# A change to a kernel

A Trainium2 kernel in raw Bass. Each change is traced through the code before it is run; then its result is given, and at the end why.

## The inputs

From the reference program:

~~~python
kernel_name = 'mk_adj_preln_d4_adj_r2_98d958'
~~~

The reference program's inputs, by name, type and shape:

~~~text
x: float32 [5120, 64]
adj: float32 [5120, 5120]
L0_gnn_W_u: float32 [64, 64]
L0_gnn_diag_u: float32 [2048]
L0_gnn_par_u: float32 [2]
L0_gnn_W_i: float32 [64, 64]
L0_gnn_diag_i: float32 [3072]
L0_gnn_par_i: float32 [2]
L0_gnn_ln_gamma: float32 [64]
L0_gnn_ln_beta: float32 [64]
L2_gnn_weights: float32 [4, 64, 64]
L2_gnn_bias: float32 [64]
L3_gnn_W: float32 [64, 64]
L3_gnn_b: float32 [64]
~~~

## The kernel

This version passes the check below. Parts that the changes do not touch are left out, as marked.

~~~python
import concourse.bass as bass
from concourse import mybir
from contextlib import ExitStack
import numpy as np
F32 = mybir.dt.float32
ALU = mybir.AluOpType
ACT = mybir.ActivationFunctionType
AX = mybir.AxisListType
P = 128
N = 5120
D = 64
U = 2048
B = 512
# ... lines 14 to 24 stand in the diff
EPS = 1e-5
RD = SUB * D
class Chain:
    def __init__(self, eng, sem):
        self.eng, self.sem, self.n = eng, sem, 0
# ... lines 30 to 33 left out
WEIGH = [5, None, None, 4, None]
# ... lines 35 to 37 left out
class Plan:
    def __init__(self):
        self.tiles = []
        self.step_tile = []
        self.rows = []
# ... lines 43 to 49 left out
        turns = set()
        covered = {(0, m): set() for m in range(NB)}
        for p in range(PASSES):
# ... lines 53 to 63 left out
            for m, k in seq:
                while ready[p, k] > len(self.step_tile) or \
                        left[m] == 1 and WEIGH[p] and len(self.step_tile) + WEIGH[p] in turns:
                    self.step_tile.append(None)
                step, n = len(self.step_tile), len(self.tiles)
                diagonal = k == m and left[m] == 1 and m != order[-1]
                fed = step + READY[p] if diagonal and p + 1 < PASSES else ready.get((p + 1, k), 1 << 30)
                dual = p + 1 < PASSES and fed <= step + LAG
                self.step_tile.append(n)
                self.tiles.append((p, m, k, dual))
                self.first_own.setdefault((p, m), n)
                self.last_own[p, m] = n
                if dual:
                    covered[p + 1, m].add(k)
                    self.duals_in.setdefault(max(step, fed), []).append(n)
                left[m] -= 1
                if left[m] == 0:
                    if WEIGH[p]:
                        turns.add(step + WEIGH[p])
                    self.row_no[p, m] = len(self.rows)
                    self.end_step[p, m] = step
                    self.ended.setdefault(step, []).append(len(self.rows))
                    self.rows.append((p, m))
# ... lines 87 to 90 left out
        turns = sorted((self.end_step[p, m] + WEIGH[p], self.row_no[p, m]) for (p, m) in self.rows if WEIGH[p])
        self.weigh_no = {r: q for q, (_, r) in enumerate(turns)}
        self.own_no, self.dual_no, count = {}, {}, 0
        last_dual_step = {}
        for s, n in enumerate(self.step_tile):
            if n is not None:
                count += 1
                self.own_no[n] = count
            for n in self.duals_in.get(s, []):
                count += 1
                self.dual_no[n] = count
                p, m, k, _ = self.tiles[n]
# ... lines 103 to 107 left out
        events = sorted((self.end_step[p, m] + d, -d, self.row_no[p, m], j)
                        for (p, m) in self.rows for j, d in enumerate(MAKE[p]))
        self.made_no = {(r, j): i + 1 for i, (_, _, r, j) in enumerate(events)}
        self.part_saved_in = {}
        for i, row in enumerate(self.dual_rows):
# ... lines 113 to 115 left out
    def bank(self, r):
        i = r - NB * (PASSES - 1)
        return r % OWN_BANKS if i < 0 else [1, 2, 0, 3, 4][i % (OWN_BANKS + DUAL_BANKS)]
    def used_no(self, n):
        return self.dual_no.get(n, self.own_no[n])
    def rows_at(self, step, delay, *passes):
        return [r for r in self.ended.get(step - delay, []) if self.rows[r][0] in passes]
    def turns_at(self, step, delay=0):
        return [r for r, (p, m) in enumerate(self.rows) if WEIGH[p] and self.end_step[p, m] + WEIGH[p] == step - delay]
def gnn_stack(nc, x_d, adj_d, wu_d, du_d, pu_d, wi_d, di_d, pi_d, gam_d, bet_d, w2_d, b2_d, w3_d, b3_d, out_d):
    plan = Plan()
    ctx = ExitStack()
    with ctx:
        def sb(name, shape, dt=F32, stack=ctx):
# ... lines 130 to 142 stand in the diff
        total = sb("total", [P, NT])
        rstd = sb("rstd", [P, NT])
        minus_half = sb("minus_half", [P, NT])
        gam = sb("gam", [P, D])
        bet = sb("bet", [P, D])
        b2 = sb("b2", [P, D])
        b3 = sb("b3", [P, D])
        w_in = sb("w_in", [D, 2, D])
        w0 = sb("w0", [D, D])
        fold_weigh = sb("fold_weigh", [P, 3, 2 * D])
        w3 = sb("w3", [D, D])
# ... lines 154 to 178 stand in the diff
        stored = [sem(f"stored{s}") for s in range(STAGED)]
# ... lines 180 to 189 stand in the diff
        t_done = sem("t_done")
        t_copied = sem("t_copied")
        t_turned = sem("t_turned")
        t_ready = sem("t_ready")
# ... lines 194 to 199 left out
        ego_copied = sem("ego_copied")
# ... lines 201 to 208 left out
        rows_ready = sem("rows_ready")
# ... lines 210 to 213 left out
        x_ready = sem("x_ready")
        deg_ready = sem("deg_ready")
        dis_ready = sem("dis_ready")
        out_ready = sem("out_ready")
# ... lines 218 to 227 stand in the diff
        LN_START = [("start", m) for m in range(NB)]
        LN_H = [x for i in range(NB + 3) for x in ((("h", i),) if i < NB else ()) + ((("x", i - 3),) if i >= 3 else ())]
        LN_PASS = [(p, m) for p, m in plan.rows if p in (0, 3)]
        LN_NO = {x: i for i, x in enumerate(LN_START + LN_H + LN_PASS)}
        CENTRED_NO = {x: i for i, x in enumerate([x for x in LN_START + LN_H + LN_PASS if x[0] != "h"])}
# ... lines 233 to 247 stand in the diff
            return v[:, :].unsqueeze(1).broadcast_to(row_shape)
# ... lines 249 to 320 stand in the diff
                    if m >= 1:
                        pe.wait_ge(ego_copied, m)
                    for a in range(SUB):
                        last = nc.tensor.transpose(ego_turning[:, a * P:(a + 1) * P], S[:, m * SUB + a, :], ident[:, :])
                    last.then_inc(ego_turned, 1)
# ... lines 326 to 332 stand in the diff
                    for a in range(SUB):
                        last = nc.tensor.matmul(ego_product[:, a, :], ego_t[r % 2][0:D, a * P:(a + 1) * P],
                                                w_in[:, 0 if r * B < U else 1, :], start=True, stop=True)
                    last.then_inc(ego_mult, 1)
# ... lines 337 to 354 stand in the diff
                if i < NB:
                    pe.wait_ge(h_added, TOTAL_TILES - NB + i + 1)
                    if i >= 2:
                        pe.wait_ge(squared, LN_NO["h", i - 2] + 1)
                    for a in range(SUB):
                        last = nc.tensor.matmul(aux[i % 2][:, a * D:(a + 1) * D], h_acc[:, i, a * P:(a + 1) * P],
                                                fold_centred[:, :], start=True, stop=True)
                    last.then_inc(h_rows, 1)
                if i == NB:
                    pe.wait_ge(squared, LN_NO["h", NB - 1] + 1)
# ... lines 365 to 394 stand in the diff
                else:
                    pe.wait_ge(rows_ready, features_made(plan.row_no[p - 1, k], len(MAKE[p - 1]) - 1))
            for s in range(N_STEPS):
                if NB - 1 + s < END_STAGES:
                    end_of_layer(NB - 1 + s)
                n = plan.step_tile[s]
                if n is not None:
                    p, m, k, dual = plan.tiles[n]
                    pe.wait_ge(whole_in[slot(n)], 16 * (n // SLOTS + 1))
                    features_wait(p, k)
                    first, last_one = plan.first_own[p, m] == n, plan.last_own[p, m] == n
                    number = NB * p + (m if p % 2 == 0 else NB - 1 - m)
                    if first:
                        before = [r for r in range(number) if plan.bank(r) == plan.bank(number)]
                        if before:
                            pe.wait_ge(y_saved, before[-1] + 1)
                        elif plan.bank(number) >= OWN_BANKS:
                            pe.wait_ge(part_saved, len(plan.dual_rows))
                    multiply(FEATURES[p][:, of(k)], whole[slot(n)], own_bank[plan.bank(number)], first, last_one) \
                        .then_inc(multiplied, 1)
                for r in plan.rows_at(s, 1, *range(PASSES)):
                    pe.wait_ge(y_saved, r + 1)
                    p = plan.rows[r][0]
# ... lines 418 to 421 left out
                    for a in range(SUB):
                        turned_y = y_sb[r % 2][:, a * P:(a + 1) * P]
                        if p in (1, 2, 3):
                            last = nc.tensor.matmul(y_wide[:, a, :], turned_y, fold_weigh[:, p - 1, :], start=True, stop=True)
                        else:
                            last = nc.tensor.transpose(y_wide[:, a, :], turned_y, ident[:, :])
                    last.then_inc(y_rows, 1)
                for r in plan.turns_at(s):
                    q, (p, m) = plan.weigh_no[r], plan.rows[r]
                    pe.wait_ge(rows_ready, features_made(r, 0))
                    if q >= 1:
                        pe.wait_ge(feat_copied, q)
                    for a in range(SUB):
                        last = nc.tensor.transpose(aux[1][0:D, a * P:(a + 1) * P], SOURCE[p][:, m * SUB + a, :], ident[:, :])
                    last.then_inc(feat_turned, 1)
                for r in plan.turns_at(s, 1):
                    q, (p, m) = plan.weigh_no[r], plan.rows[r]
# ... lines 439 to 443 left out
                    for a in range(SUB):
                        last = nc.tensor.matmul(weighed[:, a, :], feat_t[q % 2][:, a * P:(a + 1) * P], WEIGHTS[p][:, :],
                                                start=True, stop=True)
                    last.then_inc(feat_mult, 1)
                for n in plan.duals_in.get(s, []):
                    p, m, k, _ = plan.tiles[n]
# ... lines 450 to 452 left out
                    first, last_one = plan.first_dual[row] == n, plan.last_dual[row] == n
                    if first and i >= 2:
                        pe.wait_ge(part_saved, i - 1)
                    multiply(FEATURES[p + 1][:, of(k)], whole[slot(n)], dual_bank[i % 2], first, last_one) \
                        .then_inc(multiplied, 1)
        @block.scalar
        def _(act):
            def square(row, v, out):
                if row[0] == "h":
                    act.wait_ge(h_rows, row[1] + 1)
                else:
                    act.wait_ge(centred, CENTRED_NO[row] + 1)
                nc.scalar.activation(out, v, ACT.Square).then_inc(squared, 1)
            def copy_ego(m):
# ... lines 467 to 502 stand in the diff
                    nc.scalar.activation(E[:, of(i), :], aux_rows[i % 2], ACT.Copy)
                    if i >= 2:
                        act.wait_ge(var_ready, LN_NO["h", i - 2] + 1)
                    square(("h", i), aux_rows[i % 2], sq[i % 2][:, :, :])
                if 0 <= i - 3 < NB:
# ... lines 508 to 529 stand in the diff
                for i in plan.part_saved_in.get(s, []):
                    p, m = plan.dual_rows[i]
                    act.wait_ge(multiplied, plan.dual_no[plan.last_dual[p, m]])
# ... lines 533 to 539 stand in the diff
                    if q >= 2:
                        act.wait_ge(feat_mult, q - 1)
                    nc.scalar.activation(feat_t[q % 2][:, :], aux[1][0:D, :], ACT.Copy).then_inc(feat_copied, 1)
                for r in plan.rows_at(s, 4, 4):
                    p, m = plan.rows[r]
# ... lines 545 to 550 left out
        def _(dve):
            chain = Chain(dve, dve_step)
            stt = nc.vector.scalar_tensor_tensor
            def centre(row, v, m, out):
                chain.step(nc.vector.tensor_reduce(total[:, of(m)], v, AX.X, ALU.add))
                stt(out, over_features(total[:, of(m)]), -1.0 / D, v, ALU.mult, ALU.add).then_inc(centred, 1)
            def variance(row, squares, m):
                dve.wait_ge(squared, LN_NO[row] + 1)
                chain.step(nc.vector.tensor_reduce(rstd[:, of(m)], squares, AX.X, ALU.add))
                nc.vector.tensor_scalar(rstd[:, of(m)], rstd[:, of(m)], 1.0 / D, EPS, ALU.mult, ALU.add).then_inc(var_ready, 1)
            def relu_norm(row, c, m, out):
                dve.wait_ge(pow_ready, LN_NO[row] + 1)
                return stt(out, c, 0.0, over_features(rstd[:, of(m)]), ALU.max, ALU.mult)
            def sum_rows(g, m):
# ... lines 565 to 573 stand in the diff
                    variance(("start", i - 1), sq[(i - 1) % 2][:, :, :], i - 1)
                if 0 <= i - 2 < NB:
# ... lines 576 to 584 stand in the diff
                    m = i - 4
# ... lines 586 to 593 stand in the diff
                    ins = nc.vector.tensor_copy(h_acc[:, m, :], acc[m % 2][:, :])
                else:
                    ins = nc.vector.tensor_tensor(h_acc[:, m, :], acc[m % 2][:, :], h_acc[:, m, :], ALU.add)
                ins.then_inc(h_added, 1)
            def end_of_layer(i):
                if 0 <= i - 1 < NB:
                    variance(("h", i - 1), sq[(i - 1) % 2][:, :, :], i - 1)
                if 0 <= i - 2 < NB:
                    m = i - 2
# ... lines 603 to 609 stand in the diff
            def group(g, followed=True):
                for m in range(NB):
# ... lines 612 to 628 stand in the diff
                if NB - 1 + s < END_STAGES:
                    end_of_layer(NB - 1 + s)
                for r in plan.rows_at(s, MAKE[3][1], 3):
                    p, m = plan.rows[r]
                    dve.wait_ge(feat_mult, plan.weigh_no[r] + 1)
                    g = F[:, of(m), :]
                    nc.vector.tensor_tensor(g, weighed, over_nodes(b3), ALU.add).then_inc(mult_read, 1)
                    dve.wait_ge(mult_read, plan.weigh_no[r] + 1)
                    dve.wait_ge(dis_ready, 1)
# ... lines 638 to 644 stand in the diff
                    p, m = plan.rows[r]
                    if p == 0:
                        dve.wait_ge(feat_mult, plan.weigh_no[r] + 1)
                        nc.vector.tensor_tensor(X[:, of(m), :], weighed, X[:, of(m), :], ALU.add).then_inc(mult_read, 1)
# ... lines 649 to 655 stand in the diff
                for r in plan.rows_at(s, 2, *range(PASSES)):
                    p, m = plan.rows[r]
                    dve.wait_ge(y_rows, r + 1)
                    if p == 0:
                        x = X[:, of(m), :]
# ... lines 661 to 667 stand in the diff
                    elif p == 2:
                        v = E[:, of(m), :]
                        stt(v, y_part, 2.0, v, ALU.mult, ALU.subtract).then_inc(rows_ready, 1)
                        nc.vector.tensor_tensor(X[:, of(m), :], y_weighed, X[:, of(m), :], ALU.add).then_inc(y_read, 1)
# ... lines 672 to 681 stand in the diff
                        chain.step(stt(o, o, 0.0, over_features(dis[:, of(m)]), ALU.max, ALU.mult))
                        if i >= 2:
                            dve.wait_ge(out_stored[i % 2], 16 * (i // 2))
                        nc.vector.tensor_tensor(out_rows[i % 2][:, :, :], o, X[:, of(m), :], ALU.add).then_inc(out_ready, 1)
                for r in plan.rows_at(s, 1, *range(PASSES)):
                    p, m = plan.rows[r]
# ... lines 688 to 690 left out
                    if (p, m) in DUAL_NO:
                        dve.wait_ge(part_saved, DUAL_NO[p, m] + 1)
                        ins = nc.vector.tensor_tensor(y_sb[r % 2][:, :], own_bank[plan.bank(r)], part[:, m, :], ALU.add)
                    else:
                        ins = nc.vector.tensor_copy(y_sb[r % 2][:, :], own_bank[plan.bank(r)])
                    ins.then_inc(y_saved, 1)
        @block.gpsimd
        def _(pool):
# ... lines 699 to 701 left out
            chain.step(op.memset(ident[:, :], 0.0))
            chain.step(op.memset(fold[:, :], 0.0))
            op.affine_select(out=ident[:, :], in_=ident[:, :], compare_op=ALU.not_equal, fill=1.0, base=0,
                             pattern=[[-1, P]], channel_multiplier=1).then_inc(made, 1)
            op.affine_select(out=fold[:, :], in_=fold[:, :], compare_op=ALU.not_equal, fill=1.0, base=0,
                             pattern=[[-1, D]], channel_multiplier=1).then_inc(made, 1)
            pool.wait_ge(made, 2)
            op.affine_select(out=fold[:, :], in_=fold[:, :], compare_op=ALU.not_equal, fill=1.0, base=-D,
                             pattern=[[-1, D]], channel_multiplier=1).then_inc(made, 1)
            pool.wait_ge(made, 3)
            op.tensor_scalar(fold_centred[:, :], fold[:, :], -1.0 / D, None, ALU.add).then_inc(made, 1)
            def raise_variances(rows):
                for row in rows:
                    pool.wait_ge(var_ready, LN_NO[row] + 1)
                    v = rstd[:, of(row[1])]
                    op.tensor_tensor(v, v, minus_half[:, 0:SUB], ALU.pow).then_inc(pow_ready, 1)
# ... lines 718 to 720 left out
            chain.step(op.tensor_tensor(X[:, :, :], X[:, :, :], R[:, :, :], ALU.add))
            chain.step(op.tensor_tensor(X[:, :, :], X[:, :, :], bet[:, :].unsqueeze(1).broadcast_to([P, NT, D]), ALU.add))
            chain.step(op.tensor_copy(fold_weigh[:, :, 0:D], fold[:, :].unsqueeze(1).broadcast_to([P, 3, D])))
# ... lines 724 to 728 left out
            for row in LN_H:
                raise_variances([row])
                if row[0] == "h":
                    m = row[1]
                    e, x = E[:, of(m), :], X[:, of(m), :]
                    pool.wait_ge(pow_ready, LN_NO[row] + 1)
                    chain.step(op.tensor_tensor(e, e, over_features(rstd[:, of(m)]), ALU.mult))
                    chain.step(op.tensor_tensor(e, e, over_nodes(gam), ALU.mult))
                    op.tensor_tensor(x, x, e, ALU.add).then_inc(x_ready, 1)
            pool.wait_ge(deg_ready, 1)
            chain.step(op.tensor_scalar(dis[:, :], dis[:, :], 1.0, None, ALU.add))
            chain.step(op.tensor_scalar(diag[:, :], dis[:, :], 0.0, None, ALU.is_equal))
            chain.step(op.tensor_tensor(dis[:, :], dis[:, :], diag[:, :], ALU.add))
            chain.step(op.tensor_tensor(dis[:, :], dis[:, :], minus_half[:, :], ALU.pow))
            chain.step(op.tensor_scalar(diag[:, :], diag[:, :], -1.0, 1.0, ALU.mult, ALU.add))
            op.tensor_tensor(dis[:, :], dis[:, :], diag[:, :], ALU.mult).then_inc(dis_ready, 1)
# ... lines 745 to 762 left out
~~~

## The check

Each version is built for the chip and then run in the instruction-level simulator with its race detector on. The run must end, and the outputs must be finite and agree with the reference within bounds. A version can fail by a data race, a semaphore race, a deadlock, NaN or inf, wrong values, a read of memory that it has not written, or a refusal by the build. The simulator fills memory that was never written with NaN and refuses most reads of bytes that still belong to an earlier tile.

## Change 1, to the kernel above

~~~diff
--- before.py
+++ after.py
@@ -14,11 +14,19 @@
 SUB = B // P
 NB = N // B
 NT = N // P
-HALVES = 2
-HS = SUB // HALVES
+CHUNKS = 6
+GW = CHUNKS * P
+NG = -(-N // GW)
+CHUNKS_LAST = NT - (NG - 1) * CHUNKS
+TURN_BANKS = 3
+TURN_EARLY = {7: 0, 9: 1}
+SUMS_AHEAD = 4
+X_PARTS = [(0, 2), (2, 5), (5, 10)]
 PASSES = 5
-STAGED = 5
-SLOTS = STAGED + NB
+STAGED = 2
+EARLY_SLOTS = 2
+LATE_SLOTS = 3
+SLOTS = EARLY_SLOTS + NB + LATE_SLOTS
 LAG = 7
 OWN_BANKS = 3
 DUAL_BANKS = 2
@@ -130,13 +138,14 @@
             return stack.enter_context(nc.sbuf_tensor(name, shape, dt))
         def sem(name):
             return ctx.enter_context(nc.semaphore(name))
-        adj_t = nc.dram_tensor("adj_t", (NB, NB, P, SUB, B), F32, kind="Internal").ap()
-        whole = [sb(f"whole{s}", [P, SUB, B]) for s in range(STAGED)]
+        adj_t = nc.dram_tensor("adj_t", (NB, P, NG, CHUNKS * B), F32, kind="Internal").ap()
+        staged = sb("staged", [P, STAGED * CHUNKS * B])
         X = sb("X", [P, NT, D])
         E = sb("E", [P, NT, D])
         R = sb("R", [P, NT, D])
-        t_cur = sb("t_cur", [P, SUB, D])
-        deg_part = sb("deg_part", [P, NT, NB])
+        t_cur = sb("t_cur", [P, CHUNKS, D])
+        t_t = sb("t_t", [P, GW])
+        deg_part = sb("deg_part", [P, NT, NG])
         dis = sb("dis", [P, NT])
         diag = sb("diag", [P, NT])
         par = sb("par", [P, 4])
@@ -154,25 +163,35 @@
         ident = sb("ident", [P, P])
         fold = sb("fold", [P, D])
         fold_centred = sb("fold_centred", [P, D])
-        cen = [sb(f"cen{i}", [P, SUB, D]) for i in range(2)]
+        cen = [t_t[:, i * RD:(i + 1) * RD].rearrange("p (a d) -> p a d", d=D) for i in range(2)]
         sq = [sb(f"sq{i}", [P, SUB, D]) for i in range(2)]
         with ExitStack() as early:
-            raw = sb("raw", [P, NB, SUB, B], F32, early)
-            h_acc = sb("h_acc", [P, NB, B], F32, early)
-            S = sb("S", [P, NT, D], F32, early)
-            ego_t = [sb(f"ego_t{i}", [P, B], F32, early) for i in range(2)]
-        whole += [sb(f"whole{STAGED + j}", [P, SUB, B]) for j in range(NB)]
-        part = sb("part", [P, NB, B])
+            raw_flat = sb("raw", [P, NB * SUB * GW], F32, early)
+            h_flat = sb("h_acc", [P, NB * B], F32, early)
+        raw = raw_flat[:, :].rearrange("p (m a k) -> p m a k", m=NB, a=SUB)
+        raw_last = raw_flat[:, 0:NB * SUB * CHUNKS_LAST * P].rearrange("p (m a k) -> p m a k", m=NB, a=SUB)
+        h_acc = h_flat[:, :].rearrange("p (m n) -> p m n", m=NB)
+        S = h_flat[:, 0:NT * D].rearrange("p (t d) -> p t d", d=D)
+        ego_t = [h_flat[0:D, NT * D + i * B:NT * D + (i + 1) * B] for i in range(2)]
+        diag_rows = h_flat[0:NT, NT * D + 2 * B:NT * D + 2 * B + P]
+        over_last = [sb(f"over_last{j}", [P, SUB, B]) for j in range(NB)]
+        over_wide = [sb(f"over_wide{j}", [P, SUB, B]) for j in range(EARLY_SLOTS)]
         F = sb("F", [P, NT, D])
         y_sb = [sb(f"y_sb{i}", [P, B]) for i in range(2)]
         feat_t = [sb(f"feat_t{i}", [D, B]) for i in range(2)]
+        part = sb("part", [P, NB, B])
+        over_staged = [staged[:, j * SUB * B:(j + 1) * SUB * B].rearrange("p (a n) -> p a n", n=B)
+                       for j in range(LATE_SLOTS)]
+        whole = [w[:, :, :] for w in over_wide + over_last] + over_staged
         out_rows = sq
-        turned = [ctx.enter_context(nc.psum_tensor(f"turned{h}", [P, HS, B], F32)) for h in range(HALVES)]
+        turned = [ctx.enter_context(nc.psum_tensor(f"turned{i}", [P, B], F32)) for i in range(TURN_BANKS)]
         acc = [ctx.enter_context(nc.psum_tensor(f"acc{i}", [P, B], F32)) for i in range(2)]
-        aux = [ctx.enter_context(nc.psum_tensor(f"aux{i}", [P, B], F32)) for i in range(2)]
-        dual_bank = [turned[1][:, 0, :], turned[1][:, 1, :]]
-        own_bank = [acc[0][:, :], acc[1][:, :], turned[0][:, 0, :]] + dual_bank
-        weighed = turned[0][:, 1, 0:RD].rearrange("p (a d) -> p a d", d=D)
+        t_acc = ctx.enter_context(nc.psum_tensor("t_acc", [P, 2, B], F32))
+        t_rows = ctx.enter_context(nc.psum_tensor("t_rows", [P, B], F32))
+        aux = [t_acc[:, 0, :], t_rows[:, :]]
+        dual_bank = [turned[1][:, :], turned[2][:, :]]
+        own_bank = [acc[0][:, :], acc[1][:, :], turned[0][:, :]] + dual_bank
+        weighed = t_acc[:, 1, 0:RD].rearrange("p (a d) -> p a d", d=D)
         aux_rows = [a[:, 0:RD].rearrange("p (a d) -> p a d", d=D) for a in aux]
         raw_in = [sem(f"raw_in{s}") for s in range(NB)]
         whole_in = [sem(f"whole_in{s}") for s in range(SLOTS)]
@@ -180,10 +199,13 @@
         early_in = sem("early_in")
         late_in = sem("late_in")
         weights_ready = sem("weights_ready")
-        x_in = sem("x_in")
+        x_in = [sem(f"x_in{i}") for i in range(len(X_PARTS))]
+        diag_in = sem("diag_in")
+        diag_turned = sem("diag_turned")
+        diag_ready = sem("diag_ready")
         made = sem("made")
-        half_turned = sem("half_turned")
-        half_copied = sem("half_copied")
+        chunk_turned = sem("chunk_turned")
+        chunk_copied = sem("chunk_copied")
         used = sem("used")
         deg_summed = sem("deg_summed")
         h_added = sem("h_added")
@@ -218,10 +240,10 @@
         out_stored = [sem(f"out_stored{i}") for i in range(2)]
         dve_step = sem("dve_step")
         pool_step = sem("pool_step")
-        adj_v = adj_d.rearrange("(m a p) (g k) -> p m a g k", a=SUB, p=P, k=B)
+        adj_v = adj_d.rearrange("(m a p) k -> p m a k", a=SUB, p=P)
         x_v = x_d.rearrange("(t p) d -> p t d", p=P)
         out_v = out_d.rearrange("(m a p) d -> p m a d", a=SUB, p=P)
-        adj_t_v = adj_t.rearrange("m k p a n -> p m k (a n)")
+        adj_t_v = adj_t.rearrange("m p g n -> m p (g n)")
         WEIGHTS = {0: w0, 3: w3}
         SOURCE = {0: E, 3: R}
         FEATURES = [R, E, F, E, F]
@@ -233,15 +255,24 @@
         def features_made(r, j):
             return NB + plan.made_no[r, j]
         def slot(n):
-            return (STAGED + n) % SLOTS
+            return n % SLOTS
+        def chunks(g):
+            return CHUNKS_LAST if isinstance(g, int) and g == NG - 1 else CHUNKS
+        def chunk_no(g, m, c):
+            return g * (NB * CHUNKS) + (m * chunks(g) + c)
+        def raw_of(g, m):
+            return raw_last[:, m] if isinstance(g, int) and g == NG - 1 else raw[:, m]
+        def staged_of(m):
+            return staged[:, (m % STAGED) * CHUNKS * B:(m % STAGED + 1) * CHUNKS * B]
+        def stores_before(g, m):
+            return g * (16 * NB // STAGED) + 16 * (m // STAGED)
         def of(m):
             return slice(m * SUB, (m + 1) * SUB)
         row_shape = [P, SUB, D]
         y_wide = aux[0][:, :].rearrange("p (a c) -> p a c", c=2 * D)
         y_part, y_weighed = y_wide[:, :, 0:D], y_wide[:, :, D:2 * D]
-        ego_turning = turned[0][0:D, 0, :]
-        ego_product = turned[1][:, 0, 0:RD].rearrange("p (a d) -> p a d", d=D)
-        t_t = ego_t[0]
+        ego_turning = acc[0][0:D, :]
+        ego_product = acc[1][:, 0:RD].rearrange("p (a d) -> p a d", d=D)
         def over_features(v):
             return v.unsqueeze(2).broadcast_to(row_shape)
         def over_nodes(v):
@@ -249,72 +280,101 @@
         N_STEPS = plan.steps
         END_STAGES = NB + 7
         DUAL_NO = {row: i for i, row in enumerate(plan.dual_rows)}
-        TOTAL_TILES = NB * NB
+        TOTAL_TILES = NG * NB
         block = ctx.enter_context(nc.Block())
         @block.sync
         def _(sp):
-            sp.dma_start(X[:, :, :], x_v).then_inc(x_in, 16)
-            for dst, src in ((diag[:, 0:U // P], du_d.rearrange("(t p) -> p t", p=P)),
-                             (diag[:, U // P:NT], di_d.rearrange("(t p) -> p t", p=P)),
-                             (par[:, 0:2], pu_d.partition_broadcast(P)), (par[:, 2:4], pi_d.partition_broadcast(P)),
-                             (w_in[:, 0, :], wu_d), (w_in[:, 1, :], wi_d)):
-                sp.dma_start(dst, src, allow_slow_non_contiguous=True).then_inc(early_in, 16)
-            for m in range(NB):
-                sp.dma_start(raw[:, m], adj_v[:, m, :, 0, :]).then_inc(raw_in[m], 16)
+            def load_x(i):
+                t = slice(X_PARTS[i][0] * SUB, X_PARTS[i][1] * SUB)
+                sp.dma_start(X[:, t, :], x_v[:, t, :]).then_inc(x_in[i], 16)
+            def load_first(m):
+                sp.dma_start(raw[:, m], adj_v[:, m, :, 0:GW]).then_inc(raw_in[m], 16)
+            load_x(0)
+            sp.dma_start(diag_rows[0:U // P, :], du_d.rearrange("(t p) -> t p", p=P)).then_inc(diag_in, 16)
+            sp.dma_start(diag_rows[U // P:NT, :], di_d.rearrange("(t p) -> t p", p=P)).then_inc(diag_in, 16)
+            sp.dma_start(w_in[:, 0, :], wu_d).then_inc(early_in, 16)
+            sp.dma_start(w_in[:, 1, :], wi_d).then_inc(early_in, 16)
+            load_x(1)
+            load_first(0)
+            load_x(2)
+            for m in range(1, NB):
+                load_first(m)
             def store(g, m):
-                sp.wait_ge(half_copied, g * (NB * 2) + (2 * m + 2))
-                src = whole[m % STAGED][:, :, :].rearrange("p a n -> p (a n)")
-                dst = adj_t_v[:, m, g] if isinstance(g, int) else \
-                    adj_t_v[:, m, bass.ds(g, 1), :].rearrange("p g n -> p (g n)")
-                sp.dma_start(dst, src).then_inc(stored[m % STAGED], 16)
+                sp.wait_ge(chunk_copied, chunk_no(g, m, chunks(g)))
+                width = chunks(g) * B
+                dst = adj_t[m, :, g, 0:width] if isinstance(g, int) else \
+                    adj_t[m, :, bass.ds(g, 1), :].rearrange("p g n -> p (g n)")
+                sp.dma_start(dst, staged_of(m)[:, 0:width]).then_inc(stored[m % STAGED], 16)
             def load_next(g, m):
-                sp.wait_ge(half_turned, g * (NB * 2) + (2 * m + 2))
-                src = adj_v[:, m, :, g + 1, :] if isinstance(g, int) else \
-                    adj_v[:, m, :, bass.ds(g + 1, 1), :].rearrange("p a g k -> p a (g k)")
-                sp.dma_start(raw[:, m], src).then_inc(raw_in[m], 16)
+                sp.wait_ge(chunk_turned, chunk_no(g, m, chunks(g)))
+                sp.wait_ge(deg_summed, g * NB + (m + 1))
+                width = chunks(g + 1) * P if isinstance(g, int) else GW
+                src = adj_v[:, m, :, (g + 1) * GW:(g + 1) * GW + width] if isinstance(g, int) else \
+                    adj_v[:, m, :, bass.ds((g + 1) * GW, GW)]
+                sp.dma_start(raw_of(g + 1, m), src).then_inc(raw_in[m], 16)
             def load_turned(n):
                 p, m, k, dual = plan.tiles[n]
-                sp.dma_start(whole[slot(n)][:, :, :].rearrange("p a n -> p (a n)"), adj_t_v[:, m, k]) \
+                sp.dma_start(whole[slot(n)].rearrange("p a n -> p (a n)"), adj_t_v[m, :, k * SUB * B:(k + 1) * SUB * B]) \
                     .then_inc(whole_in[slot(n)], 16)
             def group(g):
                 for m in range(NB):
                     load_next(g, m)
                     store(g, m)
+            def first_load(n):
+                p, m, k, dual = plan.tiles[n]
+                g = ((k + 1) * SUB - 1) // CHUNKS
+                sp.wait_ge(stored[m % STAGED], stores_before(g, m) + 16)
+                load_turned(n)
             group(0)
-            with sp.Fori(1, NB - 1) as g:
+            with sp.Fori(1, NG - 2) as g:
                 group(g)
+            group(NG - 2)
+            for n in range(EARLY_SLOTS):
+                first_load(n)
             for j in range(NB):
-                store(NB - 1, j)
-                sp.wait_ge(half_turned, (NB - 1) * (NB * 2) + (2 * j + 2))
-                sp.wait_ge(deg_summed, (NB - 1) * NB + j + 1)
-                p, m, k, dual = plan.tiles[j]
-                sp.wait_ge(stored[m % STAGED], 16 * (2 * k + m // STAGED + 1))
-                load_turned(j)
+                store(NG - 1, j)
+                sp.wait_ge(chunk_turned, chunk_no(NG - 1, j, CHUNKS_LAST))
+                sp.wait_ge(deg_summed, (NG - 1) * NB + j + 1)
+                first_load(EARLY_SLOTS + j)
             for s in range(STAGED):
                 sp.wait_ge(stored[s], 16 * TOTAL_TILES // STAGED)
-            for n in range(NB, len(plan.tiles)):
-                if n < SLOTS:
-                    sp.wait_ge(used, TOTAL_TILES - SLOTS + n + 1)
-                else:
+            sp.wait_ge(used, TOTAL_TILES)
+            for n in range(EARLY_SLOTS + NB, len(plan.tiles)):
+                if n >= SLOTS:
                     sp.wait_ge(multiplied, plan.used_no(n - SLOTS))
                 load_turned(n)
         @block.tensor
         def _(pe):
-            def multiply(v, tile, bank, start, stop):
-                for i in range(SUB):
+            def multiply(v, tile, bank, start, stop, count=SUB):
+                for i in range(count):
                     half = slice((i % 2) * D, (i % 2 + 1) * D)
                     last = nc.tensor.matmul(bank[half, :], v[:, i, :], tile[:, i, :],
-                                            start=start and i < 2, stop=stop and i >= SUB - 2)
+                                            start=start and i < 2, stop=stop and i >= count - 2)
                 return last
             def products_for_t(g, m):
                 pe.wait_ge(raw_in[m], g * 16 + 16)
-                for a in range(SUB):
-                    half = slice((a % 2) * D, (a % 2 + 1) * D)
-                    last = nc.tensor.matmul(aux[0][half, :], E[:, m * SUB + a, :], raw[:, m, a, :],
-                                            start=(m == 0 and a < 2), stop=(m == NB - 1 and a >= SUB - 2))
+                columns = chunks(g) * P // 2
+                for pair in range(0, SUB, 2):
+                    for h in range(2):
+                        for a in (pair, pair + 1):
+                            half = slice((a % 2) * D, (a % 2 + 1) * D)
+                            last = nc.tensor.matmul(t_acc[half, h, 0:columns], E[:, m * SUB + a, :],
+                                                    raw_of(g, m)[:, a, h * columns:(h + 1) * columns],
+                                                    start=(m == 0 and a < 2), stop=(m == NB - 1 and a >= SUB - 2))
                 if m == NB - 1:
                     last.then_inc(t_done, 1)
+            def turn_chunk(g, m, c):
+                q = chunk_no(g, m, c)
+                if not isinstance(g, int) or q >= TURN_BANKS:
+                    pe.wait_ge(chunk_copied, q - (TURN_BANKS - 1))
+                bank = turned[(m * chunks(g) + c) % TURN_BANKS]
+                for a in range(SUB):
+                    last = nc.tensor.transpose(bank[:, a * P:(a + 1) * P], raw_of(g, m)[:, a, c * P:(c + 1) * P],
+                                               ident[:, :])
+                last.then_inc(chunk_turned, 1)
             pe.wait_ge(made, 4)
+            pe.wait_ge(diag_in, 16 * 2)
+            nc.tensor.transpose(t_rows[:, 0:NT], diag_rows, ident[0:NT, 0:NT]).then_inc(diag_turned, 1)
             for m in range(NB + 2):
                 if m < NB:
                     pe.wait_ge(ego_ready, m + 1)
@@ -326,7 +386,7 @@
                 if 1 <= m <= NB:
                     r = m - 1
                     if r == 0:
-                        pe.wait_ge(early_in, 16 * 6)
+                        pe.wait_ge(early_in, 16 * 4)
                     pe.wait_ge(ego_copied, r + 1)
                     if r >= 1:
                         pe.wait_ge(e_ready, r)
@@ -337,18 +397,13 @@
                 if m >= 2:
                     pe.wait_ge(e_ready, m - 1)
                     products_for_t(0, m - 2)
-            def turn_half(g, m, h):
-                if not (isinstance(g, int) and g * NB + m == 0):
-                    pe.wait_ge(half_copied, g * (NB * 2) + (2 * m + h - 1))
-                for b in range(HS):
-                    for a in range(SUB):
-                        last = nc.tensor.transpose(turned[h][:, b, a * P:(a + 1) * P],
-                                                   raw[:, m % NB, a, (h * HS + b) * P:(h * HS + b + 1) * P], ident[:, :])
-                last.then_inc(half_turned, 1)
+                if m in TURN_EARLY:
+                    for c in range(CHUNKS):
+                        turn_chunk(0, TURN_EARLY[m], c)
             def turn_t(g):
                 pe.wait_ge(t_copied, g + 1)
-                for b in range(SUB):
-                    last = nc.tensor.matmul(aux[1][:, b * D:(b + 1) * D], t_t[:, b * P:(b + 1) * P], fold[:, :],
+                for b in range(chunks(g)):
+                    last = nc.tensor.matmul(t_rows[:, b * D:(b + 1) * D], t_t[:, b * P:(b + 1) * P], fold[:, :],
                                             start=True, stop=True)
                 last.then_inc(t_turned, 1)
             def end_of_layer(i):
@@ -365,30 +420,33 @@
             def group(g, followed=True):
                 first = isinstance(g, int) and g == 0
                 for m in range(NB):
-                    if m + 1 < NB or followed:
-                        pe.wait_ge(deg_summed, g * NB + (m + 2))
-                        turn_half(g, m + 1, 0)
-                        if m == 0:
-                            turn_t(g)
-                        turn_half(g, m + 1, 1)
+                    following = (g, m + 1) if m + 1 < NB else (g + 1, 0)
+                    turns = (m + 1 < NB or followed) and not (first and m == 0)
+                    if turns:
+                        for c in range(TURN_BANKS):
+                            turn_chunk(*following, c)
+                    if m == 0:
+                        turn_t(g)
+                    if turns:
+                        for c in range(TURN_BANKS, chunks(following[0])):
+                            turn_chunk(*following, c)
                     if m == 0:
                         pe.wait_ge(t_ready, g + 1)
-                    pe.wait_ge(half_copied, g * (NB * 2) + (2 * m + 2))
+                    pe.wait_ge(chunk_copied, chunk_no(g, m, chunks(g)))
                     if not (first and m < 2):
                         pe.wait_ge(h_added, g * NB + (m - 1))
-                    multiply(t_cur, whole[m % STAGED], acc[m % 2][:, :], True, True).then_inc(used, 1)
+                    tile = staged_of(m).rearrange("p (a n) -> p a n", n=B)
+                    multiply(t_cur, tile, acc[m % 2][:, :], True, True, chunks(g)).then_inc(used, 1)
                     if followed:
                         products_for_t(g + 1, m)
                     elif m >= 1:
                         end_of_layer(m - 1)
             pe.wait_ge(e_ready, NB)
-            pe.wait_ge(deg_summed, 1)
-            for h in range(HALVES):
-                turn_half(0, 0, h)
             group(0)
-            with pe.Fori(1, NB - 1) as g:
+            with pe.Fori(1, NG - 2) as g:
                 group(g)
-            group(NB - 1, followed=False)
+            group(NG - 2)
+            group(NG - 1, followed=False)
             def features_wait(p, k):
                 if p == 0:
                     pe.wait_ge(rows_ready, k + 1)
@@ -467,36 +525,45 @@
                 act.wait_ge(ego_turned, m + 1)
                 if m >= 2:
                     act.wait_ge(ego_mult, m - 1)
-                nc.scalar.activation(ego_t[m % 2][0:D, :], ego_turning, ACT.Copy).then_inc(ego_copied, 1)
+                nc.scalar.activation(ego_t[m % 2], ego_turning, ACT.Copy).then_inc(ego_copied, 1)
+            def copy_turned(g, m, some):
+                for c in some:
+                    act.wait_ge(chunk_turned, chunk_no(g, m, c + 1))
+                    if c == 0 and not (isinstance(g, int) and g * NB + m < STAGED):
+                        act.wait_ge(stored[m % STAGED], stores_before(g, m))
+                        act.wait_ge(used, g * NB + (m - STAGED + 1))
+                    nc.scalar.activation(staged_of(m)[:, c * B:(c + 1) * B], turned[(m * chunks(g) + c) % TURN_BANKS][:, :],
+                                         ACT.Copy).then_inc(chunk_copied, 1)
+            for i, src in ((0, pu_d), (2, pi_d)):
+                act.dma_start(par[:, i:i + 2], src.partition_broadcast(P)).then_inc(early_in, 16)
+            act.wait_ge(diag_turned, 1)
+            nc.scalar.activation(diag[:, :], t_rows[:, 0:NT], ACT.Copy).then_inc(diag_ready, 1)
             for m in range(NB + 2):
                 if m < NB:
                     square(("start", m), R[:, of(m), :], sq[m % 2][:, :, :])
                 if m >= 2:
                     copy_ego(m - 2)
+                if m - 2 in TURN_EARLY:
+                    copy_turned(0, TURN_EARLY[m - 2], range(CHUNKS))
             w123_v = w2_d[1:4].rearrange("k i o -> i k o")
             for dst, src in ((w3[:, :], w3_d), (w0[:, :], w2_d[0]),
                              (fold_weigh[0:D, :, D:2 * D], w123_v), (fold_weigh[D:2 * D, :, D:2 * D], w123_v),
                              (gam[:, :], gam_d.partition_broadcast(P)), (bet[:, :], bet_d.partition_broadcast(P)),
                              (b2[:, :], b2_d.partition_broadcast(P)), (b3[:, :], b3_d.partition_broadcast(P))):
                 act.dma_start(dst, src).then_inc(late_in, 16)
-            def copy_turned(g, m):
-                for h in range(HALVES):
-                    act.wait_ge(half_turned, g * (NB * 2) + (2 * m + h + 1))
-                    if h == 0 and not (isinstance(g, int) and g * NB + m < STAGED):
-                        act.wait_ge(stored[m % STAGED], g * (16 * NB // STAGED) + 16 * (m // STAGED))
-                        act.wait_ge(used, g * NB + (m - STAGED + 1))
-                    nc.scalar.activation(whole[m % STAGED][:, h * HS:(h + 1) * HS, :], turned[h][:, :, :],
-                                         ACT.Copy).then_inc(half_copied, 1)
             def copy_t(g):
                 act.wait_ge(t_done, g + 1)
                 if not isinstance(g, int) or g > 0:
                     act.wait_ge(t_turned, g)
-                nc.scalar.activation(t_t[:, :], aux[0][:, :], ACT.Copy).then_inc(t_copied, 1)
+                columns = chunks(g) * P // 2
+                nc.scalar.activation(t_t[:, 0:2 * columns].rearrange("p (h k) -> p h k", h=2), t_acc[:, :, 0:columns],
+                                     ACT.Copy).then_inc(t_copied, 1)
             def take_t(g):
                 act.wait_ge(t_turned, g + 1)
                 if not isinstance(g, int) or g > 0:
                     act.wait_ge(used, g * NB)
-                nc.scalar.activation(t_cur[:, :, :], aux_rows[1], ACT.Copy).then_inc(t_ready, 1)
+                rows = t_rows[:, 0:chunks(g) * D].rearrange("p (a d) -> p a d", d=D)
+                nc.scalar.activation(t_cur[:, 0:chunks(g), :], rows, ACT.Copy).then_inc(t_ready, 1)
             def end_of_layer(i):
                 if i < NB:
                     act.wait_ge(h_rows, i + 1)
@@ -508,22 +575,27 @@
                     m = i - 3
                     if m >= 2:
                         act.wait_ge(var_ready, LN_NO["x", m - 2] + 1)
-                    square(("x", m), E[:, of(m), :], cen[m % 2][:, :, :])
+                    square(("x", m), E[:, of(m), :], cen[m % 2])
             def group(g, followed=True):
-                take_t(g)
-                for m in range(1, NB + 1):
-                    if m < NB or followed:
-                        copy_turned(g, m)
-                    if not followed and m >= 2:
-                        end_of_layer(m - 2)
+                for m in range(NB):
+                    following = (g, m + 1) if m + 1 < NB else (g + 1, 0)
+                    turns = (m + 1 < NB or followed) and not (isinstance(g, int) and g == 0 and m == 0)
+                    if turns:
+                        copy_turned(*following, range(TURN_BANKS))
+                    if m == 0:
+                        take_t(g)
+                    if turns:
+                        copy_turned(*following, range(TURN_BANKS, chunks(following[0])))
+                    if not followed and m >= 1:
+                        end_of_layer(m - 1)
                 if followed:
                     copy_t(g + 1)
             copy_t(0)
-            copy_turned(0, 0)
             group(0)
-            with act.Fori(1, NB - 1) as g:
+            with act.Fori(1, NG - 2) as g:
                 group(g)
-            group(NB - 1, followed=False)
+            group(NG - 2)
+            group(NG - 1, followed=False)
             for s in range(N_STEPS):
                 if NB - 1 + s < END_STAGES:
                     end_of_layer(NB - 1 + s)
@@ -533,7 +605,7 @@
                     act.wait_ge(y_saved, plan.row_no[p - 1, m] + 1)
                     nc.scalar.activation(part[:, m, :], dual_bank[i % 2], ACT.Copy).then_inc(part_saved, 1)
                 for r in plan.rows_at(s, NORM[0], 0) + plan.rows_at(s, NORM[3], 3):
-                    square(plan.rows[r], cen[r % 2][:, :, :], sq[r % 2][:, :, :])
+                    square(plan.rows[r], cen[r % 2], sq[r % 2][:, :, :])
                 for r in plan.turns_at(s, 2):
                     q = plan.weigh_no[r]
                     act.wait_ge(feat_turned, q + 1)
@@ -565,9 +637,11 @@
                 dve.wait_ge(raw_in[m], g * 16 + 16)
                 out = deg_part[:, of(m), g] if isinstance(g, int) else \
                     deg_part[:, of(m), bass.ds(g, 1)].rearrange("p a g -> p (a g)")
-                nc.vector.tensor_reduce(out, raw[:, m], AX.X, ALU.add).then_inc(deg_summed, 1)
-            dve.wait_ge(x_in, 16)
+                nc.vector.tensor_reduce(out, raw_of(g, m), AX.X, ALU.add).then_inc(deg_summed, 1)
             for i in range(NB + 4):
+                for j, (first, _) in enumerate(X_PARTS):
+                    if i == first:
+                        dve.wait_ge(x_in[j], 16)
                 if i < NB:
                     centre(("start", i), X[:, of(i), :], i, R[:, of(i), :])
                 if 0 <= i - 1 < NB:
@@ -576,9 +650,10 @@
                     m = i - 2
                     chain.step(relu_norm(("start", m), R[:, of(m), :], m, R[:, of(m), :]))
                     if m == 0:
-                        dve.wait_ge(early_in, 16 * 6)
+                        dve.wait_ge(early_in, 16 * 4)
                         chain.step(nc.vector.tensor_tensor(par[:, 0:1], par[:, 0:1], par[:, 1:2], ALU.mult))
                         chain.step(nc.vector.tensor_tensor(par[:, 2:3], par[:, 2:3], par[:, 3:4], ALU.mult))
+                        dve.wait_ge(diag_ready, 1)
                     nc.vector.tensor_tensor(S[:, of(m), :], R[:, of(m), :], over_features(diag[:, of(m)]),
                                             ALU.mult).then_inc(ego_ready, 1)
                 if 0 <= i - 4 < NB:
@@ -586,8 +661,8 @@
                     dve.wait_ge(ego_mult, m + 1)
                     stt(E[:, of(m), :], ego_product, par[:, 0:1] if m * B < U else par[:, 2:3], R[:, of(m), :],
                         ALU.mult, ALU.add).then_inc(e_ready, 1)
-                    if m < NB - 1:
-                        sum_rows(0, m)
+            for m in range(SUMS_AHEAD):
+                sum_rows(0, m)
             def add_h(g, m):
                 dve.wait_ge(used, g * NB + (m + 1))
                 if isinstance(g, int) and g == 0:
@@ -603,7 +678,7 @@
                     dve.wait_ge(x_ready, m + 1)
                     centre(("x", m), X[:, of(m), :], m, E[:, of(m), :])
                 if 0 <= i - 4 < NB:
-                    variance(("x", i - 4), cen[(i - 4) % 2][:, :, :], i - 4)
+                    variance(("x", i - 4), cen[(i - 4) % 2], i - 4)
                 if 0 <= i - 5 < NB:
                     m = i - 5
                     relu_norm(("x", m), E[:, of(m), :], m, R[:, of(m), :]).then_inc(rows_ready, 1)
@@ -612,17 +687,21 @@
                     if m == 0 and not (isinstance(g, int) and g == 0):
                         dve.wait_ge(h_added, g * NB)
                     add_h(g, m)
-                    if m == 0:
+                    if isinstance(g, int) and g == 0:
+                        if SUMS_AHEAD + m < NB:
+                            sum_rows(0, SUMS_AHEAD + m)
+                    elif m == 0:
                         sum_rows(g, NB - 1)
-                    elif followed:
+                    if followed and m >= 1:
                         sum_rows(g + 1, m - 1)
                     if not followed and m >= 1:
                         end_of_layer(m - 1)
             group(0)
-            with dve.Fori(1, NB - 1) as g:
+            with dve.Fori(1, NG - 2) as g:
                 group(g)
+            group(NG - 2)
             dve.wait_ge(late_in, 16 * 8)
-            group(NB - 1, followed=False)
+            group(NG - 1, followed=False)
             dve.wait_ge(deg_summed, TOTAL_TILES)
             nc.vector.tensor_reduce(dis[:, :], deg_part[:, :, :], AX.X, ALU.add).then_inc(deg_ready, 1)
             for s in range(N_STEPS):
@@ -638,7 +717,7 @@
                     nc.vector.tensor_tensor(g, g, over_features(dis[:, of(m)]), ALU.mult).then_inc(rows_ready, 1)
                 for r in plan.rows_at(s, MAKE[3][0], 3):
                     p, m = plan.rows[r]
-                    relu_norm((p, m), cen[r % 2][:, :, :], m, R[:, of(m), :]).then_inc(rows_ready, 1)
+                    relu_norm((p, m), cen[r % 2], m, R[:, of(m), :]).then_inc(rows_ready, 1)
                 for r in plan.rows_at(s, NORM[3], 3):
                     variance(plan.rows[r], sq[r % 2][:, :, :], plan.rows[r][1])
                 for r in plan.turns_at(s, 2):
@@ -649,7 +728,7 @@
                         dve.wait_ge(mult_read, plan.weigh_no[r] + 1)
                 for r in plan.rows_at(s, MAKE[0][0], 0):
                     p, m = plan.rows[r]
-                    relu_norm((p, m), cen[r % 2][:, :, :], m, E[:, of(m), :]).then_inc(rows_ready, 1)
+                    relu_norm((p, m), cen[r % 2], m, E[:, of(m), :]).then_inc(rows_ready, 1)
                     chain.step(nc.vector.tensor_tensor(X[:, of(m), :], X[:, of(m), :], over_nodes(b2), ALU.add))
                 for r in plan.rows_at(s, NORM[0], 0):
                     variance(plan.rows[r], sq[r % 2][:, :, :], plan.rows[r][1])
@@ -661,7 +740,7 @@
                         chain.step(nc.vector.tensor_tensor(x, y_part, x, ALU.add))
                         nc.vector.tensor_tensor(x, y_weighed, x, ALU.add).then_inc(y_read, 1)
                         dve.wait_ge(y_read, r + 1)
-                        centre((p, m), x, m, cen[r % 2][:, :, :])
+                        centre((p, m), x, m, cen[r % 2])
                     elif p == 1:
                         nc.vector.tensor_copy(F[:, of(m), :], y_part).then_inc(rows_ready, 1)
                         nc.vector.tensor_tensor(X[:, of(m), :], y_weighed, X[:, of(m), :], ALU.add).then_inc(y_read, 1)
@@ -672,10 +751,10 @@
                     elif p == 3:
                         nc.vector.tensor_tensor(X[:, of(m), :], y_weighed, X[:, of(m), :], ALU.add).then_inc(y_read, 1)
                         dve.wait_ge(y_read, r + 1)
-                        centre((p, m), X[:, of(m), :], m, cen[r % 2][:, :, :])
+                        centre((p, m), X[:, of(m), :], m, cen[r % 2])
                     else:
                         i = r - 4 * NB
-                        o = cen[r % 2][:, :, :]
+                        o = cen[r % 2]
                         chain.step(nc.vector.tensor_tensor(o, y_part, F[:, of(m), :], ALU.add))
                         nc.vector.tensor_tensor(o, y_weighed, o, ALU.add).then_inc(y_read, 1)
                         dve.wait_ge(y_read, r + 1)
~~~

### Trace

**Step 1. The hunks.**
- Constants: CHUNKS=6, GW=768, NG=7, CHUNKS_LAST=40-36=4, TURN_BANKS=3, SUMS_AHEAD=4, STAGED=2, SLOTS=2+10+3=15.
- SBUF: `staged` replaces five `whole` tiles; `raw` widens; `S`, `ego_t` and `diag_rows` move into `h_flat`; `cen` moves into `t_t`; the late tiles are re-laid.
- PSUM: three `turned` banks, two `acc`, two in `t_acc`, one `t_rows`.
- Semaphores: `x_in` becomes a list; `diag_in`, `diag_turned`, `diag_ready`, `chunk_turned` and `chunk_copied` are new.
- SP: first loads, `store`, `load_next`, `first_load`, later loads.
- PE: diag transpose, `products_for_t`, `turn_chunk`, early turns, `group`.
- Act: `copy_turned`, `copy_t`, `take_t`, parameter DMAs.
- DVE: `sum_rows` order changes, and `raw_of`, split x waits and `diag_ready` come in.

**Step 2. Space.** Persistent bytes per partition: staged 24576, X/E/R 30720, t_cur 1536, t_t 3072, deg_part 1120, dis and diag 320, par 16, total/rstd/minus_half 480, gam to b3 1024, w_in 512, w0 256, fold_weigh 1536, w3 256, ident/fold/fold_centred 1024, sq 2048. The sum is 68496. Early adds 122880+20480=143360, giving 211856, against about 208 KiB = 212992. Late is 98304+10240+4096+4096+20480=137216, which is smaller. It fits, narrowly. PSUM is 3+2+2+1=8 banks.

**Step 3. Diag.** du fills 16 rows and di 24, so `diag_rows` is [40,128]; PE waits `diag_in` 32 and `made` 4, and transposes into t_rows[:,0:40] with a 40x40 identity. Act copies and DVE waits `diag_ready`. `early_in` now has two increments from SP and two from Act, so 64 is the full count. Both are in order.

**Step 4. Turn banks.** Does a bank get overwritten before its copy? Chunk q waits `chunk_copied` >= q-2, so chunk q-3 is copied. Since 6 is a multiple of 3 and the last group starts at q=360, (m*chunks+c)%3 agrees with q%3. Early turning at PE m=7 needs Act's m=9 trip, which needs `ego_turned` 8 and `ego_mult` 6; PE has issued both before it turns. No cycle.

**Step 5. Staged and stores.** copy_turned(g,m) waits stored >= 80g+16(m//2) and used >= 10g+m-1, which are exactly store and multiply (g,m-2). Only one store per semaphore is in flight, so the DMA partial-count hazard does not arise. adj_t chunk j sits at j*512 in the flattened (g n), and tile k reads k*2048 onward, which matches.

**Step 6. t.** `t_acc` takes 384 columns in each of two banks, with start on a<2 per bank and half; the halves are different quadrants, so the clears do not cross. turn_t(g) waits `t_copied`, and products(g+1) follow it on PE. After turn_t(0), `t_rows` is rewritten only after PE has waited `t_ready`. This part holds.

**Step 7. Overlays late.** over_last[j] is bytes 8192j of raw, exactly raw_last[j], and is loaded after its turn and its sum. over_wide covers 81920 to 98304, which is raw[6] and raw[7]; SP has by then passed load_next(5,9). over_staged ends at 24576 bytes and waits for all stores and `used` 70. `cen` over t_t: Act passed `t_turned` 7 before squaring into it. `part` over h_acc is written only after pass 0 has used features of every row, thus after every h read.

**Step 8. deg_summed as a reader count.** SP refills raw with:
`sp.wait_ge(chunk_turned, chunk_no(g, m, chunks(g)))`
`sp.wait_ge(deg_summed, g * NB + (m + 1))`
This assumes that sum number 10g+m+1 is sum (g,m). The DVE order by hand: the prologue gives (0,0) to (0,3), counts 1 to 4. group(0), m=0: (0,4) is 5. m=1: (0,5) is 6, then `sum_rows(g + 1, m - 1)` gives (1,0) as 7. m=2: (0,6) is 8, (1,1) is 9. m=3: (0,7) is 10, (1,2) is 11. m=4: (0,8) is 12, (1,3) is 13. m=5: (0,9) is 14, (1,4) is 15. Trips m=6 to 9 give (1,5) to (1,8), 16 to 19; group 1 then makes (1,9) number 20, so the order is right from there, the middle groups and group 6 (count 70) included.

In group 0, load_next(0,6) waits 7, which is met by (1,0), before (0,6) at 8. load_next(0,7) waits 8 but needs 10; (0,8) waits 9 but needs 12; (0,9) waits 10 but needs 14. Does the other wait cover it?

**Step 9. The chain through chunk_turned.** PE turns (0,6) on trip m=5, before multiply(0,5). The last `h_added` wait before that is multiply(0,4): `pe.wait_ge(h_added, g * NB + (m - 1))` = 3, met by add_h(0,2). On DVE, sum (0,6) comes just after add_h(0,2), so it is not covered. Act's copy of (0,6) waits `used` 5, which is multiply(0,4) again. products_for_t(1,4) waits raw_in[4], whose load waited for `deg_summed` 5 only. SP's previous trip waited for 6. So nothing makes the DMA into raw[:,6] wait for DVE's read of the old raw[:,6].

The same gap of one instruction holds for (0,7), where multiply(0,5) waits 4 and the sum follows add_h(0,3); likewise for (0,8) and (0,9).

**Step 10. What it costs.** In time, the sum may well finish early: it is 3072 fp32 columns, and PE is held by the load of raw[4]. Values may therefore stay right. The order is still absent: a read on DVE and a DMA write of the same bytes, linked only by a count that another sum meets. The Trainium skill's SBUF page keeps DMA and engine ports apart, so no port arbitration supplies an order either.

**Step 11. Deadlock check of the same waits.** Count 7 needs (1,0), whose load waits only count 1 and the early turn; counts 8 to 10 need sums after add_h(0,2) and add_h(0,3), which PE feeds. No hang.

**Step 12. Forecast.** Slots, banks, space and stores close. The one fault is the interleaved sum order in group 0 against `deg_summed` thresholds written for a row-by-row order, met first at the refill of raw[:,6]. A data race is expected; a pass remains possible if the detector credits the count actually reached at the wait.

Verdict before the run: it fails with a data race (chance of passing: 25 in 100).

### Result

The version failed with a data race.

~~~text
RaceCondition: Single-core race (core 0)
WRITE(raw) without proper synchronization with prior op READ(raw) which is DVE instruction #83, but this WRITE is only synchronized with DVE instructions through #82. The current op is SDMA packets on HWDGE queue of SP (qSPDynamicHW) engines 0,1,2,3,4,5,6,7,8,9,10,11,12,13,14,15 (#29 on engine 0).
Prior Instruction I-7808 : DVE TensorReduce wait:S[raw_in6]>=16 out=[dt.float32@deg_part_set+168:[[280, 128], [7, 4]]] in=[dt.float32@raw_set+18432:[[30720, 128], [768, 4], [1, 768]]] op=AluOpType.add axis=AxisListType.X  update:S[deg_summed]++1
Current Instruction I-101 :  SP DMACopy wait:S[deg_summed]>=7 out=[dt.float32@raw_set+18432:[[30720, 128], [768, 4], [1, 768]]] in=[dt.float32@in_adj_dram_set+15729408:[[5120, 128], [655360, 4], [1, 768]]] queue=qSPDynamicHW mode=Copy oob_is_err=True cce_op=AluOpType.bypass single_packet=False ant_dge_precooked=True  update:S[raw_in6]+=16
~~~

## Trying a fix

Steps 8 and 9 found this fault. The message's WRITE is the load from `load_next(0, 6)`, released by `S[deg_summed]>=7`; its READ, DVE #83, is sum (0,6), number 8. The refills of `raw[:, 7]` to `raw[:, 9]` carry the same slip and are mended too.

~~~diff
--- before.py
+++ after.py
@@ -308,5 +308,6 @@
             def load_next(g, m):
                 sp.wait_ge(chunk_turned, chunk_no(g, m, chunks(g)))
-                sp.wait_ge(deg_summed, g * NB + (m + 1))
+                between = max(0, m - SUMS_AHEAD - 1) if isinstance(g, int) and g == 0 else 0
+                sp.wait_ge(deg_summed, g * NB + (m + 1 + between))
                 width = chunks(g + 1) * P if isinstance(g, int) else GW
                 src = adj_v[:, m, :, (g + 1) * GW:(g + 1) * GW + width] if isinstance(g, int) else \
~~~

For group 0, rows 6 to 9, the thresholds become 8, 10, 12 and 14, exactly the numbers of their own sums; other rows keep theirs. The new risk is a deadlock. Count 14 needs only `add_h(0, 5)` and sums up to (1,3), whose loads precede `load_next(0, 9)` on SP, so none is expected. Space is unchanged. An overlay or semaphore race hidden behind this first fault remains the main risk. Chance of passing: 82 in 100.

The patched version passed the check.

The pass confirms the thresholds 8, 10, 12 and 14 and shows no second fault under this check; the patched version was not run on a chip. The patch cures the fault. It gives up only the early release of four refills in group 0. No other printed place needs mending. The forecast's "needs only" is too narrow: sum (0,9), count 14, also waits for `raw_in[9]`, filled by `load_first(9)`, which SP issues earlier.

## Why change 1 failed

A count orders only the increments that must come before it. `sp.wait_ge(deg_summed, g * NB + (m + 1))` proves sum (g,m) done only if that sum is among the first `g * NB + m + 1` sums on DVE; the rule comes from the code and the message. Before the change DVE summed in row order, which makes this true for every row, and PE waited on `deg_summed` before each turn that released a refill. A chip would be exposed too, since DMA and VectorE are independent and could corrupt a degree sum; how often is not run.

The trace in hindsight. The forecast was right. Step 8 decided it by listing the order of DVE's sums, and step 9 closed the other path and placed the gap at one instruction.

Steps 8 and 9 hold when recounted, and so do step 2's space total of 211856 and step 11's finding of no hang.

On step 12's doubt, the failing result shows that the detector did not credit sum (0,6) to a wait that the first seven sums already meet; what count had been reached when the wait passed is not printed. Whether values stay right, raised in step 10, is not run. Rows 7 to 9 have the same gap but are not named by the message; the patched version covers them as well.

To carry over. When a change reorders or interleaves the instructions that increment one shared counter, list the new increment order and recheck every wait that turns a loop index into a threshold, together with any other chain that might still cover it.
